# A change to a kernel

A Trainium2 kernel in raw Bass. Each change is traced through the code before it is run; then its result is given, and at the end why.

## The inputs

From the reference program:

~~~python
kernel_name = 'mk_adaln_d1_jaxref_r8_02bd31'
~~~

The reference program's inputs, by name, type and shape:

~~~text
L0_attn_x: float32 [8, 512, 128]
L0_attn_Wq: float32 [128, 128]
L0_attn_Wk: float32 [128, 128]
L0_attn_Wv: float32 [128, 256]
L0_attn_Wg: float32 [128, 256]
L0_attn_gk_w1: float32 [128, 16]
L0_attn_gk_w2: float32 [16, 128]
L0_attn_gk_b: float32 [128]
L0_attn_Wo: float32 [256, 128]
L0_attn_rms_w: float32 [64]
L0_ffn_router_w: float32 [8, 128]
L0_ffn_w1: float32 [8, 512, 128]
L0_ffn_w2: float32 [8, 128, 512]
L0_c: float32 [8, 128]
L0_wmod: float32 [128, 768]
~~~

## The kernel

This version passes the check below. Parts that the changes do not touch are left out, as marked.

~~~python
from contextlib import ExitStack
import numpy as np
import concourse.bass as bass
from concourse import mybir
F32 = mybir.dt.float32
F32R = mybir.dt.float32r
I32, U32 = mybir.dt.int32, mybir.dt.uint32
ALU = mybir.AluOpType
ACT = mybir.ActivationFunctionType
AX = mybir.AxisListType
P = 128
B, T, D = 8, 512, 128
H, HK, HV = 4, 32, 64
DK, DV = H * HK, H * HV
LR = 16
C = T // P
SUB = 32
NS = P // SUB
E, HID = 8, 512
KH = HID // P
# ... lines 21 to 25 left out
N = B * T
TOP = 2
BT = 256
BH = BT // P
REG = N + BT
SPARE = E * REG
# ... lines 32 to 38 stand in the diff
RW = D + 2
def build_program(nc, x, cT, wmod, wq, wk, wvg, gk_w1, gk_w2, gk_b, wo, rms_w, rwT, w1T, w2T, out):
    rows_dram = nc.dram_tensor("expert_rows", (ROWS, RW), F32, kind="Internal").ap()
    y_dram = nc.dram_tensor("expert_out", (TOP * N, D), F32, kind="Internal").ap()
    with ExitStack() as ctx:
        def sb(name, shape, dt=F32):
            return ctx.enter_context(nc.sbuf_tensor(name, shape, dt))
# ... lines 46 to 51 left out
        Id = sb("Id", [P, P])
        X = sb("X", [P, B, C, D])
        GBr = sb("GBr", [P, B, D])
        Count = sb("Count", [P, C + 1, E])
        PadP = sb("PadP", [P, 1])
# ... lines 57 to 66 stand in the diff
        Wvg = sa("Wvg", [P, 2 * DV])
        W1k, W2k = sa("W1k", [P, LR]), sa("W2k", [LR, DK])
        Gb = sa("Gb", [P, 1])
        Wo = sa("Wo", [P, 2, D])
# ... lines 71 to 74 left out
        Ones = sa("Ones", [P, P])
# ... lines 76 to 80 left out
        RegE = sa("RegE", [P, E])
        Jn = sa("Jn", [P, NBLK])
# ... lines 83 to 86 left out
        Rows = [sa(f"Rows{u}", [P, 4, D]) for u in range(2)]
        St6 = sa("St6", [P, 2, C, 6])
        Pad = sa("Pad", [P, 1])
        MV = sa("MV", [P, 2, C, 2])
        LnV, Rstd = sa("LnV", [P, 2, C]), sa("Rstd", [P, 2, C])
# ... lines 92 to 100 stand in the diff
        Decay = sa("Decay", [P, C])
        KT = sa("KT", [P, C, NS, P])
        KE = sa("KE", [P, C, P])
        QE = sa("QE", [P, T])
        WoR = QE[:, 0:2 * D].rearrange("p (j d) -> p j d", j=2)
        QB = sa("QB", [P, H, T])
        QS = sa("QS", [P, T])
        VG = sa("VG", [P, C, DV])
        Sg = [sa(f"Sg{u}", [P, C, DV]) for u in range(2)]
        KEt = sa("KEt", [P, 3, P])
        PT = [sa(f"PT{i}", [P, H, P]) for i in range(2)]
        S = [sa(f"S{c}", [P, DV]) for c in range(3)]
        Stmp = sa("Stmp", [P, 2, DV])
        Sgn = Stmp[:].rearrange("p a v -> p (a v)").rearrange("p (j d) -> p j d", j=4)
        O = sa("O", [P, C, DV])
# ... lines 116 to 122 stand in the diff
        Rk = sa("Rk", [P, 2, C, E, E])
        Sm = sa("Sm", [P, 4, C, E])
        Sel = sa("Sel", [P, C, E])
        Sel2 = sa("Sel2", [P, TOP, C, E])
        Pick = sa("Pick", [P, 2, TOP, C, E])
        Slot = sa("Slot", [P, TOP, C])
        SlotI = [sa(f"SlotI{u}", [P, TOP, C], U32) for u in range(2)]
# ... lines 130 to 149 stand in the diff
                 "ket sc_ps pt ds_ps s_tmp s_st o_ps o_sb sq ms lnms rms onrm ogat at_ps at_g x2 bn2 mv2 lnv2 rstd2 "
# ... lines 151 to 157 stand in the diff
            if isinstance(value, int) and value <= 0:
                return
            eng.wait_ge(s[name], value)
        block = ctx.enter_context(nc.Block())
        def last(b):
            return isinstance(b, int) and b == B - 1
        def output_gate(eng, ops, b, u):
            wait(eng, "o_sb", 2 * b + 2)
            wait(eng, "sq", b + 1)
            wait(eng, "vg", C * b + C)
# ... lines 168 to 174 stand in the diff
            ops.tensor_tensor(H2[:], H2[:], Rows[u][:, 2:3, :].to_broadcast([P, C, D]), ALU.mult).then_inc(s["h2"], 1)
            wait(eng, "h2", 2 * b + 1)
# ... lines 177 to 183 stand in the diff
            def turn(t, parity):
                for name, k in steps:
                    if not isinstance(t, int) or 0 <= t + k < B:
                        piece[name](t + k, (parity + k) % 2)
            first = max(behind + START, 2 - ahead)
            pairs = (B - 1 - ahead - first) // 2
            for t in range(-ahead, first):
                turn(t, t % 2)
# ... lines 192 to 199 stand in the diff
                    a(j + 2, (r + 2) % RING, turn + (r + 2) // RING)
# ... lines 201 to 215 stand in the diff
        def result(eng, ops, b, n, names):
            added, scaled, done = names
            eng.wait_ge(s[f"y_in{b}"], 16 * TOP)
            ops.tensor_tensor(Y[:, b, 0, :, :], Y[:, b, 0, :, :], Y[:, b, 1, :, :], ALU.add).then_inc(s[added], 1)
# ... lines 220 to 224 left out
        def _(sp):
# ... lines 226 to 238 left out
            sp.dma_start(W2[:], w2T.rearrange("p e (k d) -> p e k d", k=KH)).then_inc(s["w2_in"], 16)
            with sp.Fori(0, E - 1) as e:
                wait(sp, "w_lo", e + 1)
                sp.dma_start(Stage[:, 0, :], w1T[:, bass.ds(e + 1, 1), :].rearrange("p o n -> p (o n)")).then_inc(s["stage"], 16)
# ... lines 243 to 271 stand in the diff
            yv = y_dram.rearrange("(k b c p) d -> p b k c d", p=P, c=C, b=B)
            for b in range(B):
                for k in range(TOP):
                    sp.dma_start(Y[:, b, k, :, :], yv[:, b, k, :, :]).then_inc(s[f"y_in{b}"], 16)
# ... lines 276 to 284 left out
        def _(pool):
# ... lines 286 to 317 left out
                nc.gpsimd.tensor_tensor(PadP[:], Id[:, 0:1], Id[:, 0:1], ALU.mult).then_inc(s["held"], 1)
# ... lines 319 to 330 left out
                nc.gpsimd.tensor_tensor(W1[:, b, 1, :], Stage[:, 0, :], W1[:, b, 0, :].bitcast(F32), ALU.subtract).then_inc(s["w_lo"], 1)
            def gate_output(b, u):
                if not last(b):
                    output_gate(pool, nc.gpsimd, b, u)
            def project(b, u):
                if not last(b):
                    add_attention(pool, nc.gpsimd, b)
            def rows(b, u):
# ... lines 339 to 345 stand in the diff
                wait(pool, "w01", b + 1)
                carry_wait()
                for k in range(TOP):
                    for c in range(C):
# ... lines 350 to 369 stand in the diff
        @block.scalar
        def _(act):
            nc.scalar.preload_act_table_set("natural_log_exp_and_others")
# ... lines 373 to 388 left out
            def norm1(b, u):
                rstd(b, 0, "mv1", "lnv1", "rstd1")
            def norm2(b, u):
                rstd(b, 1, "mv2", "lnv2", "rstd2")
            def transpose(b, u):
                wait(act, "cols", 2)
                wait(act, "xT1", b + 1)
                nc.scalar.activation(HT[:], psT[:], ACT.Identity, scale=Cols[:, 1, bass.ds(b, 1)],
# ... lines 397 to 403 stand in the diff
                nc.scalar.mul(Q[:], pjB[:], float(HK ** -0.5)).then_inc(s["q_sb"], 1)
            def gates(b, u):
                wait(act, "gl_ps", b + 1)
                wait(act, "cum", b)
                nc.scalar.activation(GL[:], pjA[:], ACT.Identity, bias=Gb[:]).then_inc(s["gl_sb"], 1)
            def keys_copy(b, u):
# ... lines 410 to 468 left out
            def gb_rows(b, u):
                wait(act, "rows_fin", b + 1)
                nc.scalar.copy(GBr[:, b, :], Rows[u][:, 3, :]).then_inc(s["gb_row"], 1)
            def rms(b, u):
                wait(act, "ms", b + 1)
                nc.scalar.activation(Ms[:, 1, :], Ms[:, 0, :], ACT.Ln, scale=1.0 / HV, bias=EpsC[:]).then_inc(s["lnms"], 1)
                wait(act, "lnms", b + 1)
# ... lines 476 to 502 stand in the diff
                    wait(act, "h_ps", j * HB + (n + 1))
                    if n == 0:
                        wait(act, "y_ps", j - 1)
                    nc.scalar.activation(G[r % 2][:, k, :], psH[r % 2][n][:].rearrange("p (k t) -> p k t", k=KB),
                                         ACT.Gelu).then_inc(s["gelu"], 1)
# ... lines 508 to 515 stand in the diff
            dve.wait_ge(s["silu_act"], 3)
            v.scalar_tensor_tensor(SC[:, 3, :], CT[:], 0.0, SC[:, 2, :], ALU.min, ALU.subtract).then_inc(s["silu_dve"], 1)
            dve.wait_ge(s["silu_act"], 4)
            v.tensor_tensor(SilC[:], CT[:], SC[:, 3, :], ALU.mult).then_inc(s["silu_dve"], 1)
# ... lines 520 to 559 left out
                v.scalar_tensor_tensor(GL[:], GL[:], 0.0, Ln1[:], ALU.min, ALU.subtract).then_inc(s["g16"], 1)
# ... lines 561 to 599 left out
            def scores(b, u):
                wait(dve, "rows_ps", b)
                v.tensor_copy(SilB[:], SilC[:, bass.ds(b, 1)].to_broadcast([P, P])).then_inc(s["silu_b"], 1)
            def state(b, u):
# ... lines 604 to 609 stand in the diff
                for c in (1, 2):
                    wait(dve, "s_tmp", 2 * b + c)
                    wait(dve, "s_st", 3 * b + c)
                    v.scalar_tensor_tensor(S[c][:], S[c - 1][:], Decay[:, c:c + 1], Stmp[:, c - 1, :],
                                           ALU.mult, ALU.add).then_inc(s["s_st"], 1)
            def output(b, u):
# ... lines 616 to 630 left out
            def rms_norm(b, u):
# ... lines 632 to 634 left out
                wait(dve, "rms", b + 1)
                v.tensor_tensor(O[:].rearrange("p c (h v) -> p (c h) v", h=H), O[:].rearrange("p c (h v) -> p (c h) v", h=H),
                                Ms[:, 1, :].rearrange("p (n o) -> p n o", o=1).to_broadcast([P, C * H, HV]), ALU.mult).then_inc(s["onrm"], 1)
            def project(b, u):
# ... lines 639 to 645 stand in the diff
            def rows(b, u):
                wait(dve, f"scat{u}", (b - u) * (16 * TOP * C // 2))
                v.tensor_copy(HR[u][:, :, :, D:D + 1].rearrange("p k c o -> p k (c o)").bitcast(I32), Place[:, b, :, :]).then_inc(s["row_id"], 1)
            def logits(b, u):
# ... lines 650 to 652 left out
            def logits_copy(b, u):
# ... lines 654 to 661 left out
                v.tensor_reduce(R1[:, 0, :], LG[:], axis=AX.X, op=ALU.max).then_inc(s["route"], 1)
# ... lines 663 to 665 left out
                v.tensor_tensor(rk[1], rk[1], bf, ALU.mult).then_inc(s["route"], 1)
# ... lines 667 to 670 left out
                v.tensor_tensor(rk[0], rk[0], rk[1], ALU.add).then_inc(s["route"], 1)
# ... lines 672 to 690 left out
                v.tensor_reduce(R1[:, 1, :], Sm[:, 1, :, :], axis=AX.X, op=ALU.add).then_inc(s["route"], 1)
# ... lines 692 to 702 left out
                v.tensor_tensor(pick[0], sel2, flat(Sm[:, 3, :, :]), ALU.mult).then_inc(s["route"], 1)
# ... lines 704 to 707 left out
            def slots(b, u):
# ... lines 709 to 713 left out
                v.tensor_tensor(Sm[:, 0, :, :], psT[:, 2 * C * E:3 * C * E].rearrange("p (c e) -> p c e", c=C),
                                RegE[:].rearrange("p (o e) -> p o e", o=1).to_broadcast([P, C, E]), ALU.add).then_inc(s["slot"], 1)
                wait(dve, "slot", b + 1)
                v.tensor_tensor(pick[1], sel2, flat(Sm[:, 0, :, :]), ALU.mult).then_inc(s["route"], 1)
                wait(dve, "route", 9 * b + 8)
# ... lines 719 to 761 stand in the diff
                                    min_val=0, max_val=E - 1)
                v.tensor_copy(W1b[r % 2][:], W1[:, bass.ds(at, 1), :, :].rearrange("p o a n -> p (o a) n")).then_inc(s["w1_b"], 1)
                wait(dve, "xt_ps", j + 1)
# ... lines 765 to 778 stand in the diff
        @block.tensor
        def _(pe):
            mm = nc.tensor.matmul
            pe.wait_ge(s["wmod_in"], 16)
            pe.wait_ge(s["silu_dve"], 2)
            for j in range(2):
                ins = mm(psT[:, j * B:(j + 1) * B], Wmod[:, j * D:(j + 1) * D], SilC[:], start=True, stop=True)
# ... lines 786 to 788 left out
            def transpose(b, u):
                wait(pe, "xhat1", C * b + C)
                wait(pe, "rows", b)
                for c in range(C):
                    ins = nc.tensor.transpose(psT[:, c * P:(c + 1) * P], Xh[:, c, :], Id[:])
                ins.then_inc(s["xT1"], 1)
            def query(b, u):
                pe.wait_ge(s["proj_in"], 96)
                wait(pe, "hT", b + 1)
                wait(pe, "vg", C * b)
                mm(pjA[0:LR, :], W1k[:], HT[:], start=True, stop=True).then_inc(s["uT_ps"], 1)
            def query_q(b, u):
# ... lines 801 to 807 stand in the diff
            def values(b, u, c):
                if c == 0:
# ... lines 810 to 841 left out
            def scores(b, u):
                wait(pe, "ktil", (NS + 1) * b + NS + 1)
                wait(pe, "s_tmp", 2 * b)
                for c in range(3):
                    ins = nc.tensor.transpose(psK[:, c * P:(c + 1) * P], KE[:, c, :], Id[:])
                ins.then_inc(s["ket_ps"], 1)
# ... lines 848 to 853 stand in the diff
                wait(pe, "vg", C * b + C)
                for c in range(3):
                    ds = psD[:, c * DV:(c + 1) * DV] if c < 2 else psK[:, 0:DV]
                    ins = mm(ds, KEt[:, c, :], VG[:, c, 0:DV], start=True, stop=True)
# ... lines 858 to 865 stand in the diff
            def project(b, u):
                wait(pe, "wo_fin", 1)
                wait(pe, "oT", 2 * b + 2)
                wait(pe, "o_sb", 2 * b + 2)
                for c in range(C):
                    for j in range(2):
                        ins = mm(psO[:, c * P:(c + 1) * P], OT[:, j, c * P:(c + 1) * P], Wo[:, j, :],
                                 start=(j == 0), stop=(j == 1))
                ins.then_inc(s["at_ps"], 1)
            def logits(b, u):
# ... lines 876 to 879 left out
                for c in range(C):
                    ins = nc.tensor.transpose(psT[:, c * P:(c + 1) * P], H2[:, c, :], Id[:])
                ins.then_inc(s["xT2"], 1)
            def logits_mm(b, u):
                wait(pe, "h2T", b + 1)
                wait(pe, "attn_in", 64)
                for c in range(C):
                    ins = mm(psT[:, c * E:(c + 1) * E], H2T[:, c * P:(c + 1) * P], Rw[:], start=True, stop=True)
                ins.then_inc(s["lg_ps"], 1)
# ... lines 889 to 923 stand in the diff
                wait(pe, "w1_b", j + 1)
                wait(pe, "gelu", (j - 1) * HB)
                for n in range(HB):
                    for i in range(KB):
                        k = n * KB + i
                        o = psH[r % 2][n][:, i * BT:(i + 1) * BT]
                        w1 = [W1b[r % 2][:, part, k * P:(k + 1) * P] for part in range(2)]
                        mm(o, w1[0], XThi[r % 2][:], start=True, stop=False)
                        mm(o, w1[0], XTlo[r % 2][:], start=False, stop=False)
                        ins = mm(o, w1[1], XThi[r % 2][:], start=False, stop=True)
# ... lines 934 to 948 stand in the diff
    from concourse.bass_utils import run_bass_kernel_spmd
# ... lines 950 to 976 left out
~~~

## The check

Each version is built for the chip and then run in the instruction-level simulator with its race detector on. The run must end, and the outputs must be finite and agree with the reference within bounds. A version can fail by a data race, a semaphore race, a deadlock, NaN or inf, wrong values, a read of memory that it has not written, or a refusal by the build. The simulator fills memory that was never written with NaN and refuses most reads of bytes that still belong to an earlier tile. The race detector takes semaphore waits and drains, with what follows from them, as order. Queue order serves between TensorE's matmuls and transposes, except in the row-tile case below; on another engine it does not order a compute instruction's write after an earlier compute instruction's read, whatever the distance. It also counts as data races, when nothing orders them, two engines on one PSUM bank and 32-partition quadrant, reads included; two matmuls from different row tiles of one tiling mode into one bank and quadrant; and two Pool instructions in which different Q7 cores both read or both write the same 16 partitions, the cores being counted from each operand's start partition. A wait on an engine's compute instruction covers its earlier compute instructions. Most reads of SBUF or PSUM bytes last written under another tensor's name are refused, padding included.

## Change 1, to the kernel above

~~~diff
--- before.py
+++ after.py
@@ -32,7 +32,11 @@
 ROWS = SPARE + BT
 RING = 4
 NBLK = (TOP * N + E * (BT - 1)) // BT
-TURNS = (NBLK - 2) // RING
+EARLY = B - 2
+EB = 16
+LATE = NBLK - EB
+assert EB % RING == 0 and EB * BT <= TOP * T * EARLY - E * (BT - 1) + BT - 1
+TURNS = (LATE - 2) // RING
 POOL_OUT = (1, 5)
 DVE_OUT = tuple(b for b in range(B) if b not in POOL_OUT)
 START = 1
@@ -57,10 +61,17 @@
         PadRow = sb("PadRow", [P, BH, RW])
         Tab = sb("Tab", [P, 2, NBLK], I32)
         PadAt = sb("PadAt", [P, E], I32)
+        XR = [sb(f"XR{r}", [P, BH, RW]) for r in range(RING)]
+        Ids = [sb(f"Ids{r}", [P, BH, 2], U32) for r in range(RING)]
+        W1b = [sb(f"W1b{u}", [P, 2, HID], F32R) for u in range(2)]
+        XThi = [sb(f"XThi{u}", [P, BT], F32R) for u in range(2)]
+        XTlo = [sb(f"XTlo{u}", [P, BT], F32R) for u in range(2)]
+        G = [sb(f"G{u}", [P, KH, BT]) for u in range(2)]
+        YS = [sb(f"YS{r}", [P, BH, D]) for r in range(RING)]
         a_ctx = ExitStack()
         def sa(name, shape, dt=F32):
             return a_ctx.enter_context(nc.sbuf_tensor(name, shape, dt))
-        Stage = sa("Stage", [P, 2, HID])
+        Stage = sa("Stage", [P, 1, HID])
         Wmod = sa("Wmod", [P, MODS * D])
         CT = sa("CT", [P, B])
         Wq, Wk = sa("Wq", [P, DK]), sa("Wk", [P, DK])
@@ -92,9 +103,9 @@
         Xh = sa("Xh", [P, C, D])
         HT = sa("HT", [P, T])
         H2T = sa("H2T", [P, T])
-        UT = sa("UT", [LR, T])
         Q, K = sa("Q", [P, T]), sa("K", [P, C, P])
         GL, Ln1 = sa("GL", [P, T]), sa("Ln1", [P, T])
+        UT = Ln1[0:LR, :]
         Cum = sa("Cum", [P, C, NS, SUB])
         ExpQ = sa("ExpQ", [P, 2, T])
         ExpB = sa("ExpB", [P, T])
@@ -116,7 +127,7 @@
         Ms = sa("Ms", [P, 2, C * H])
         OT = sa("OT", [P, 2, T])
         Sq = OT[:].rearrange("p j t -> p (j t)").rearrange("p (c v) -> p c v", c=C)
-        At = sa("At", [P, C, D])
+        At = Stmp[:].rearrange("p a v -> p (a v)").rearrange("p (c d) -> p c d", c=C)
         H2 = sa("H2", [P, C, D])
         HR = [sa(f"HR{u}", [P, TOP, C, RW]) for u in range(2)]
         LG = sa("LG", [P, C, E])
@@ -130,20 +141,18 @@
         R1 = sa("R1", [P, 4, C])
         Nb = sa("Nb", [P, 4, E])
         NbI = sa("NbI", [P, 2, E], I32)
-        Le = Stage[:].rearrange("p a n -> p (a n)")[:, 0:2 * NBLK * E].rearrange("p (a j e) -> p a j e", a=2, e=E)
-        Bl = sa("Bl", [P, 4, NBLK])
+        Le = Stage[:].rearrange("p a n -> p (a n)")[:, 0:2 * LATE * E].rearrange("p (a j e) -> p a j e", a=2, e=E)
+        Bl = sa("Bl", [P, 4, LATE])
+        NbE = sa("NbE", [P, 6, E])
+        LeE = Stage[:].rearrange("p a n -> p (a n)")[:, 0:2 * EB * E].rearrange("p (a j e) -> p a j e", a=2, e=E)
+        BlE = sa("BlE", [P, 4, EB])
         a_ctx.close()
-        XR = [sb(f"XR{r}", [P, BH, RW]) for r in range(RING)]
-        Ids = [sb(f"Ids{r}", [P, BH, 2], U32) for r in range(RING)]
-        W1b = [sb(f"W1b{u}", [P, 2, HID], F32R) for u in range(2)]
-        XThi = [sb(f"XThi{u}", [P, BT], F32R) for u in range(2)]
-        XTlo = [sb(f"XTlo{u}", [P, BT], F32R) for u in range(2)]
-        G = [sb(f"G{u}", [P, KH, BT]) for u in range(2)]
-        YS = [sb(f"YS{r}", [P, BH, D]) for r in range(RING)]
         Y = sb("Y", [P, B, TOP, C, D])
         psA = [bank(f"ps{i}") for i in range(8)]
         psT, pjA, pjB, psS0, psS1, psK, psD, psO = psA
-        psX, psH, psY = (psA[0], psA[7]), (psA[1:3], psA[3:5]), psA[5:7]
+        psX, psY = psS1[:, 0:BT], psS0[:, 0:BT]
+        psH = ((pjA, pjB), (psK, psD))
+        CNT = 3 * C * E
         names = ("c_in wmod_in proj_in attn_in ident_a ident const silu_b cols_ps cols rows_ps rows rows_used rows_mul "
                  "rows_fin wo_fin bn1 mv1 lnv1 rstd1 xhat1 xT1 hT uT_ps uT q_ps q_sb gl_ps gl_sb k_ps k_sb vg_ps abs1 "
                  "ex1 ln1 g16 cum difk difq expk expq expb ktil qe hmask qblk qs ket_ps "
@@ -151,7 +160,7 @@
                  "xhat2 h2 xT2 h2T lg_ps lg row_h row_id rk4 sh ex sel sel2 carry count pos_ps slot w01 slotu scat0 scat1 "
                  "stage w2_in w_hi w_lo cnt_ps tab_row tab_e pad_at padrow pads table gb_row decay xt_ps xt_hi xt_lo h_ps "
                  "gelu w1_b y_ps ys0 ys1 ysum ygb yfin ysum_p ygb_p yfin_p out_dma silu_act silu_dve rk01 rows_ab oT_ps held "
-                 "xin0 xin1 route ids xblk0 xblk1 xblk2 xblk3 ysc0 ysc1 ysc2 ysc3 xin2 vg oT ").split()
+                 "cnt_e cnt_sb xin0 xin1 route ids xblk0 xblk1 xblk2 xblk3 ysc0 ysc1 ysc2 ysc3 xin2 vg oT ").split()
         names += [f"y_in{b}" for b in range(B)]
         s = {n: sem(n) for n in names}
         def wait(eng, name, value):
@@ -168,7 +177,7 @@
             ops.tensor_tensor(O[:], O[:], Sg[u][:], ALU.mult).then_inc(s["ogat"], 1)
         def add_attention(eng, ops, b):
             wait(eng, "at_g", b + 1)
-            ops.tensor_tensor(X[:, b, :, :], X[:, b, :, :], At[:], ALU.add).then_inc(s["x2"], 1)
+            ops.tensor_tensor(X[:, b, :, :], X[:, b, :, :], At, ALU.add).then_inc(s["x2"], 1)
         def modulate(eng, ops, b, u):
             wait(eng, "xhat2", b * C + C)
             wait(eng, "rows_fin", b + 1)
@@ -177,7 +186,7 @@
             ops.tensor_tensor(H2[:], H2[:], Rows[u][:, 1:2, :].to_broadcast([P, C, D]), ALU.add).then_inc(s["h2"], 1)
         def part(piece, which):
             return lambda b, u: piece(b, u, which)
-        def pipeline(eng, order, **piece):
+        def pipeline(eng, order, drain, blocks, **piece):
             steps = [(word[:-2], int(word[-2:])) for word in order.split()]
             assert sorted(n for n, k in steps) == sorted(piece)
             ahead, behind = max(k for n, k in steps), -min(k for n, k in steps)
@@ -192,8 +201,17 @@
             with eng.Fori(0, pairs) as i:
                 for j in range(2):
                     turn(i * 2 + (first + j), (first + j) % 2)
-            for t in range(first + 2 * pairs, B + behind):
+            for t in range(first + 2 * pairs, B - 1):
                 turn(t, t % 2)
+            rest = [(name, b) for name, k in steps for b in range(B - 1 + k, B)]
+            done = [word.split(":") for word in drain.split() if ":" in word]
+            assert sorted(rest) == sorted((name, int(b)) for name, b in done)
+            for word in drain.split():
+                if ":" in word:
+                    name, b = word.split(":")
+                    piece[name](int(b), int(b) % 2)
+                else:
+                    blocks(word)
         def block_pipeline(a, b, c):
             def step(j, r, turn, rest):
                 if rest >= 2:
@@ -201,15 +219,21 @@
                 if rest >= 1:
                     b(j + 1, (r + 1) % RING, turn + (r + 1) // RING)
                 c(j, r, turn)
-            a(0, 0, 0)
-            a(1, 1, 0)
-            b(0, 0, 0)
-            return step
+            def early(word):
+                if word == "fill":
+                    a(0, 0, 0)
+                    a(1, 1, 0)
+                    b(0, 0, 0)
+                    return
+                first, _, end = word.partition("-")
+                for j in range(int(first), int(end or first) + 1):
+                    step(j, j % RING, j // RING, 2)
+            return step, early
         def run_blocks(eng, step):
             with eng.Fori(0, TURNS) as i:
                 for r in range(RING):
-                    step(i * RING + r, r, i, 2)
-            for j in range(TURNS * RING, NBLK):
+                    step(i * RING + (EB + r), r, i + EB // RING, 2)
+            for j in range(EB + TURNS * RING, NBLK):
                 step(j, j % RING, j // RING, NBLK - 1 - j)
         def nothing(j, r, turn):
             pass
@@ -243,29 +267,31 @@
             sp.wait_ge(s["padrow"], 2)
             pad = PadRow[:]
             sp.dma_start(rows_dram[SPARE:SPARE + BT, :].rearrange("(j p) d -> p j d", p=P), pad).then_inc(s["pads"], 16)
+            def first_row(j):
+                return sp.value_load(Tab[0:1, 0, j:j + 1] if isinstance(j, int) else Tab[0:1, 0, bass.ds(j, 1)], min_val=0, max_val=SPARE)
+            def load(at, r):
+                sp.dma_start(XR[r][:], rows_dram[bass.ds(at, BT), :].rearrange("(j p) d -> p j d", p=P)).then_inc(s[f"xblk{r}"], 16)
+            def next_load(j, r):
+                wait(sp, "xt_ps", j + (1 - RING))
+                wait(sp, "ids", j + (1 - RING))
+                load(first_row(j), r)
+            for u in range(2):
+                sp.wait_ge(s[f"scat{u}"], 16 * TOP * C * EARLY // 2)
+            sp.wait_ge(s["tab_row"], 1)
+            for j in range(EB):
+                next_load(j, j % RING)
             sp.wait_ge(s["pad_at"], 1)
             for e in range(E):
                 at = sp.value_load(PadAt[0:1, e:e + 1], min_val=e * REG, max_val=e * REG + N)
                 sp.dma_start(rows_dram[bass.ds(at, BT), :].rearrange("(j p) d -> p j d", p=P), pad).then_inc(s["pads"], 16)
-            def first_row(j):
-                return sp.value_load(Tab[0:1, 0, j:j + 1] if isinstance(j, int) else Tab[0:1, 0, bass.ds(j, 1)], min_val=0, max_val=SPARE)
-            def load(at, r):
-                sp.dma_start(XR[r][:], rows_dram[bass.ds(at, BT), :].rearrange("(j p) d -> p j d", p=P)).then_inc(s[f"xblk{r}"], 16)
-            sp.wait_ge(s["tab_row"], 1)
-            rows = [first_row(r) for r in range(RING)]
             sp.wait_ge(s["pads"], 16 * (E + 1))
             for u in range(2):
                 sp.wait_ge(s[f"scat{u}"], 16 * TOP * C * B // 2)
-            for r in range(RING):
-                load(rows[r], r)
-            def next_load(j, r):
-                wait(sp, "xt_ps", j + (1 - RING))
-                wait(sp, "ids", j + (1 - RING))
-                load(first_row(j), r)
-            with sp.Fori(0, NBLK // RING - 1) as i:
+            sp.wait_ge(s["tab_row"], 2)
+            with sp.Fori(0, LATE // RING) as i:
                 for r in range(RING):
-                    next_load(i * RING + (RING + r), r)
-            for j in range(NBLK // RING * RING, NBLK):
+                    next_load(i * RING + (EB + r), r)
+            for j in range(EB + LATE // RING * RING, NBLK):
                 next_load(j, j % RING)
             for r in range(RING):
                 sp.wait_ge(s[f"ysc{r}"], 16 * BH * len(range(r, NBLK, RING)))
@@ -339,7 +365,7 @@
                 if not last(b):
                     modulate(pool, nc.gpsimd, b, u)
             def scatter(b, u):
-                wait(pool, "held", b)
+                wait(pool, "held", b + 6 if last(b) else b)
                 wait(pool, "slotu", b + 1)
                 wait(pool, "row_h", TOP * b + TOP)
                 wait(pool, "row_id", b + 1)
@@ -350,20 +376,22 @@
                         nc.gpsimd.indirect_dma_start(
                             rows_dram, bass.IndirectOffsetOnAxis(ap=SlotI[u][:, k, c:c + 1], axis=0), HR[u][:, k, c, :], None,
                             bounds_check=ROWS - 1, oob_is_err=False).then_inc(s[f"scat{u}"], 16)
-            pipeline(pool, (
-                "p1_keys+1 p1_starts+1 p2_project+0 p3_scatter-1 p3_rows+0 p2_weights+1 "
-                "p2_outgate+1"),
-                     p1_keys=keys, p1_starts=queries_start, p2_weights=low_parts, p2_outgate=gate_output,
-                     p2_project=project, p3_rows=rows, p3_scatter=scatter)
             def c(j, r, turn):
-                wait(pool, "held", j + B)
+                wait(pool, "held", j + B if not isinstance(j, int) or j >= 6 else j + B - 1)
                 wait(pool, f"ys{r % 2}", turn * (BH * RING // 2) + (r // 2 + 1) * BH)
                 carry_wait()
                 for half in range(BH):
                     nc.gpsimd.indirect_dma_start(
                         y_dram, bass.IndirectOffsetOnAxis(ap=Ids[r][:, half, 0:1], axis=0), YS[r][:, half, :], None,
                         bounds_check=TOP * N - 1, oob_is_err=False).then_inc(s[f"ysc{r}"], 16)
-            run_blocks(pool, block_pipeline(nothing, nothing, c))
+            step, early = block_pipeline(nothing, nothing, c)
+            pipeline(pool, (
+                "p1_keys+1 p1_starts+1 p2_project+0 p3_scatter-1 p3_rows+0 p2_weights+1 "
+                "p2_outgate+1"),
+                     "p2_project:7 p3_scatter:6 p3_rows:7 0-5 p3_scatter:7 6-15", early,
+                     p1_keys=keys, p1_starts=queries_start, p2_weights=low_parts, p2_outgate=gate_output,
+                     p2_project=project, p3_rows=rows, p3_scatter=scatter)
+            run_blocks(pool, step)
             pool.wait_ge(s["gb_row"], B)
             for n, b in enumerate(POOL_OUT):
                 result(pool, nc.gpsimd, b, n, ("ysum_p", "ygb_p", "yfin_p"))
@@ -397,7 +425,8 @@
                                      bias=Cols[:, 0, bass.ds(b, 1)]).then_inc(s["hT"], 1)
             def query(b, u):
                 wait(act, "uT_ps", b + 1)
-                nc.scalar.copy(UT[:], pjA[0:LR, :]).then_inc(s["uT"], 1)
+                wait(act, "g16", b)
+                nc.scalar.copy(UT, pjA[0:LR, :]).then_inc(s["uT"], 1)
             def query_copy(b, u):
                 wait(act, "q_ps", b + 1)
                 wait(act, "qs", b)
@@ -476,27 +505,13 @@
                 nc.scalar.activation(Ms[:, 1, :], Ms[:, 1, :], ACT.Exp, scale=-0.5).then_inc(s["rms"], 1)
             def output_transpose(b, u, j):
                 wait(act, "oT_ps", 2 * b + j + 1)
-                nc.scalar.copy(OT[:, j, :], (psS0, psS1)[j][:]).then_inc(s["oT"], 1)
+                nc.scalar.copy(OT[:, j, :], ((psT, psO) if last(b) else (psS0, psS1))[j][:]).then_inc(s["oT"], 1)
             def logits(b, u):
                 wait(act, "xT2", b + 1)
                 nc.scalar.copy(H2T[:], psT[:]).then_inc(s["h2T"], 1)
             def rank(b, u):
                 wait(act, "sh", b + 1)
                 nc.scalar.activation(Sm[:, 1, :, :], Sm[:, 0, :, :], ACT.Exp).then_inc(s["ex"], 1)
-            pipeline(act, (
-                "p2_keysT+0 p1_norm+1 p2_rows+0 p2_weights+0 p1_transpose+1 "
-                "p2_output01+0 p1_rank+1 p1_query+1 p3_norm-1 p1_gates+1 p1_keycopy+1 p1_loggates+1 "
-                "p2_output23+0 p2_squares+0 p1_values01+1 p3_logits-1 p2_gbrow+0 p1_values23+1 p2_rms+0 "
-                "p1_differences+1 p1_decays+1 p2_transpose0+0 p2_transpose1+0 p1_starts+1 p3_rank-1 "
-                "p1_keys+1"),
-                     p1_norm=norm1, p1_transpose=transpose, p1_rank=query, p1_query=query_copy, p1_gates=gates,
-                     p1_keycopy=keys_copy, p1_loggates=log_gates, p1_values01=part(values, range(0, 2)),
-                     p1_values23=part(values, range(2, 4)), p1_differences=differences, p1_decays=decays,
-                     p1_starts=decays_start, p1_keys=keys,
-                     p2_keysT=scores, p2_rows=modulation, p2_weights=state, p2_output01=part(output, 0),
-                     p2_output23=part(output, 1), p2_squares=squares, p2_gbrow=gb_rows, p2_rms=rms,
-                     p2_transpose0=part(output_transpose, 0), p2_transpose1=part(output_transpose, 1),
-                     p3_norm=norm2, p3_logits=logits, p3_rank=rank)
             def b(j, r, turn):
                 for n in range(HB):
                     k = slice(n * KB, (n + 1) * KB)
@@ -508,8 +523,31 @@
             def a(j, r, turn):
                 wait(act, "xt_ps", j + 1)
                 wait(act, "h_ps", j * HB - HB)
-                nc.scalar.copy(XThi[r % 2][:], psX[r % 2][:, 0:BT]).then_inc(s["xt_hi"], 1)
-            run_blocks(act, block_pipeline(a, b, nothing))
+                nc.scalar.copy(XThi[r % 2][:], psX).then_inc(s["xt_hi"], 1)
+            step, early_blocks = block_pipeline(a, b, nothing)
+            def early(word):
+                if word in ("exp", "gelu"):
+                    nc.scalar.preload_act_table_set({"exp": "natural_log_exp_and_others", "gelu": "gelu_and_others"}[word])
+                else:
+                    early_blocks(word)
+            pipeline(act, (
+                "p2_keysT+0 p1_norm+1 p2_rows+0 p2_weights+0 p1_transpose+1 "
+                "p2_output01+0 p1_rank+1 p1_query+1 p3_norm-1 p1_gates+1 p1_keycopy+1 p1_loggates+1 "
+                "p2_output23+0 p2_squares+0 p1_values01+1 p3_logits-1 p2_gbrow+0 p1_values23+1 p2_rms+0 "
+                "p1_differences+1 p1_decays+1 p2_transpose0+0 p2_transpose1+0 p1_starts+1 p3_rank-1 "
+                "p1_keys+1"),
+                     "p2_keysT:7 p2_rows:7 p2_weights:7 p2_output01:7 p3_norm:6 p2_output23:7 p2_squares:7 p3_logits:6 "
+                     "p2_gbrow:7 p2_rms:7 p3_rank:6 gelu fill 0 p2_transpose0:7 p2_transpose1:7 1 2 exp p3_norm:7 gelu 3 "
+                     "p3_logits:7 4 5 exp p3_rank:7 gelu 6-15", early,
+                     p1_norm=norm1, p1_transpose=transpose, p1_rank=query, p1_query=query_copy, p1_gates=gates,
+                     p1_keycopy=keys_copy, p1_loggates=log_gates, p1_values01=part(values, range(0, 2)),
+                     p1_values23=part(values, range(2, 4)), p1_differences=differences, p1_decays=decays,
+                     p1_starts=decays_start, p1_keys=keys,
+                     p2_keysT=scores, p2_rows=modulation, p2_weights=state, p2_output01=part(output, 0),
+                     p2_output23=part(output, 1), p2_squares=squares, p2_gbrow=gb_rows, p2_rms=rms,
+                     p2_transpose0=part(output_transpose, 0), p2_transpose1=part(output_transpose, 1),
+                     p3_norm=norm2, p3_logits=logits, p3_rank=rank)
+            run_blocks(act, step)
         @block.vector
         def _(dve):
             v = nc.vector
@@ -604,6 +642,7 @@
                 wait(dve, "ds_ps", b + 1)
                 v.tensor_tensor(S[0][:], psD[:, 0:DV], hm, ALU.mult).then_inc(s["s_st"], 1)
                 wait(dve, "rows_used", b)
+                wait(dve, "x2", b)
                 for c in (1, 2):
                     v.tensor_tensor(Stmp[:, c - 1, :], psD[:, DV:2 * DV] if c == 1 else psK[:, 0:DV], hm,
                                     ALU.mult).then_inc(s["s_tmp"], 1)
@@ -639,7 +678,7 @@
                 wait(dve, "at_ps", b + 1)
                 wait(dve, "x2", b)
                 wait(dve, "rows_used", b + 1)
-                v.tensor_tensor(At[:], psO[:].rearrange("p (c d) -> p c d", c=C), Rows[u][:, 0:1, :].to_broadcast([P, C, D]),
+                v.tensor_tensor(At, psO[:].rearrange("p (c d) -> p c d", c=C), Rows[u][:, 0:1, :].to_broadcast([P, C, D]),
                                 ALU.mult).then_inc(s["at_g"], 1)
                 if last(b):
                     add_attention(dve, v, b)
@@ -719,43 +758,62 @@
                 v.tensor_reduce(Slot[:].rearrange("p k c -> p (k c)"), pickr[1], axis=AX.X, op=ALU.add).then_inc(s["route"], 1)
                 wait(dve, "route", 9 * b + 9)
                 v.tensor_copy(SlotI[u][:], Slot[:]).then_inc(s["slotu"], 1)
-            pipeline(dve, (
-                "p1_stats+1 p2_mask0+0 p1_norm+1 p2_mask1+0 p2_state+0 p3_stats-1 p2_rows+0 p2_rowgates+0 "
-                "p3_norm-1 p2_mask2+0 p3_places-1 p2_mask3+0 p1_loggates+1 p1_sums+1 p3_rows-1 "
-                "p1_differences+1 p2_squares+0 p1_diffq+1 p2_rms+0 p3_logits-1 p1_keys01+1 p1_keys23+1 "
-                "p3_rank-1 p1_keysend+1 p3_counts-1 p2_project+0 p3_softmax-1 p3_slots-1 p2_silu+1"),
-                     p1_stats=stats1, p1_norm=norm1, p1_loggates=values, p1_sums=sums, p1_differences=differences,
-                     p1_diffq=differences_q, p1_keys01=part(keys, range(0, 2)), p1_keys23=part(keys, range(2, 4)),
-                     p1_keysend=keys_end, p2_silu=scores, p2_mask0=part(masked, 0),
-                     p2_mask1=part(masked, 1), p2_state=state, p2_rows=output, p2_rowgates=row_gates,
-                     p2_mask2=part(masked, 2), p2_mask3=part(masked, 3),
-                     p2_squares=rms, p2_rms=rms_norm, p2_project=project, p3_stats=stats2, p3_norm=norm2,
-                     p3_places=rows, p3_rows=logits, p3_logits=logits_copy, p3_rank=rank, p3_counts=counts,
-                     p3_softmax=softmax, p3_slots=slots)
+                if isinstance(b, int) and b == EARLY - 1:
+                    wait(dve, "cnt_e", 1)
+                    v.tensor_copy(NbE[:, 0, :], psT[:, CNT:CNT + E]).then_inc(s["cnt_sb"], 1)
+                    wait(dve, "cnt_sb", 1)
             chain = [0]
             def link(ins):
                 chain[0] += 1
                 ins.then_inc(s["table"], 1)
                 dve.wait_ge(s["table"], chain[0])
-            dve.wait_ge(s["cnt_ps"], 1)
-            dve.wait_ge(s["w_lo"], E)
-            link(v.tensor_copy(Nb[:, 0, :], psT[:, 0:E]))
-            v.tensor_tensor(PadAt[:], Nb[:, 0, :], RegE[:], ALU.add).then_inc(s["pad_at"], 1)
-            link(v.tensor_scalar(NbI[:, 0, :], Nb[:, 0, :], float(BT - 1), None, ALU.add))
-            link(v.tensor_scalar(NbI[:, 1, :], NbI[:, 0, :], BT.bit_length() - 1, None, ALU.logical_shift_right))
-            link(v.tensor_copy(Nb[:, 1, :], NbI[:, 1, :]))
-            link(v.tensor_tensor_scan(Nb[:, 2, :], Ones[:, 0:E], Nb[:, 1, :], 0.0, ALU.mult, ALU.add))
-            ends = Nb[:, 2, :].rearrange("p (o e) -> p o e", o=1).to_broadcast([P, NBLK, E])
-            jn = Jn[:].rearrange("p (j o) -> p j o", o=1).to_broadcast([P, NBLK, E])
-            link(v.tensor_tensor(Le[:, 0, :, :], ends, jn, ALU.is_le))
-            link(v.tensor_reduce(Bl[:, 0, :], Le[:, 0, :, :], axis=AX.X, op=ALU.add))
-            v.tensor_scalar(Tab[:, 1, :], Bl[:, 0, :], float(E - 1), None, ALU.min).then_inc(s["tab_e"], 1)
-            link(v.tensor_tensor(Le[:, 1, :, :], Le[:, 0, :, :], Nb[:, 1, :].rearrange("p (o e) -> p o e", o=1).to_broadcast([P, NBLK, E]), ALU.mult))
-            link(v.tensor_reduce(Bl[:, 1, :], Le[:, 1, :, :], axis=AX.X, op=ALU.add))
-            link(v.tensor_tensor(Bl[:, 2, :], Jn[:], Bl[:, 1, :], ALU.subtract))
-            link(v.tensor_scalar(Bl[:, 3, :], Bl[:, 0, :], float(REG), None, ALU.mult))
-            link(v.scalar_tensor_tensor(Bl[:, 0, :], Bl[:, 2, :], float(BT), Bl[:, 3, :], ALU.mult, ALU.add))
-            v.tensor_scalar(Tab[:, 0, :], Bl[:, 0, :], float(SPARE), None, ALU.min).then_inc(s["tab_row"], 1)
+            def early_table():
+                dve.wait_ge(s["w_lo"], E)
+                f, ends = NbE[:, 1, :], NbE[:, 2, :]
+                link(v.tensor_copy(NbI[:, 0, :], NbE[:, 0, :]))
+                link(v.tensor_scalar(NbI[:, 1, :], NbI[:, 0, :], BT.bit_length() - 1, None, ALU.logical_shift_right))
+                link(v.tensor_copy(f, NbI[:, 1, :]))
+                link(v.tensor_tensor_scan(ends, Ones[:, 0:E], f, 0.0, ALU.mult, ALU.add))
+                over = lambda a: a.rearrange("p (o e) -> p o e", o=1).to_broadcast([P, EB, E])
+                jn = Jn[:, 0:EB].rearrange("p (j o) -> p j o", o=1).to_broadcast([P, EB, E])
+                link(v.tensor_tensor(LeE[:, 0, :, :], over(ends), jn, ALU.is_le))
+                link(v.tensor_reduce(BlE[:, 0, :], LeE[:, 0, :, :], axis=AX.X, op=ALU.add))
+                v.tensor_copy(Tab[:, 1, 0:EB], BlE[:, 0, :]).then_inc(s["tab_e"], 1)
+                link(v.tensor_tensor(LeE[:, 1, :, :], LeE[:, 0, :, :], over(f), ALU.mult))
+                link(v.tensor_reduce(BlE[:, 1, :], LeE[:, 1, :, :], axis=AX.X, op=ALU.add))
+                link(v.tensor_tensor(BlE[:, 2, :], Jn[:, 0:EB], BlE[:, 1, :], ALU.subtract))
+                link(v.tensor_scalar(BlE[:, 3, :], BlE[:, 0, :], float(REG), None, ALU.mult))
+                v.scalar_tensor_tensor(Tab[:, 0, 0:EB], BlE[:, 2, :], float(BT), BlE[:, 3, :], ALU.mult, ALU.add).then_inc(s["tab_row"], 1)
+                dve.wait_ge(s["tab_e"], 1)
+            def late_table():
+                took, before, ahead = NbE[:, 3, :], NbE[:, 4, :], NbE[:, 5, :]
+                link(v.tensor_scalar(took, NbE[:, 2, :], float(EB), None, ALU.min))
+                link(v.tensor_tensor(before, NbE[:, 2, :], NbE[:, 1, :], ALU.subtract))
+                link(v.tensor_scalar(before, before, float(EB), None, ALU.min))
+                link(v.tensor_tensor(took, took, before, ALU.subtract))
+                dve.wait_ge(s["cnt_ps"], 1)
+                link(v.tensor_copy(Nb[:, 0, :], psT[:, CNT:CNT + E]))
+                v.tensor_tensor(PadAt[:], Nb[:, 0, :], RegE[:], ALU.add).then_inc(s["pad_at"], 1)
+                link(v.tensor_scalar(NbI[:, 0, :], Nb[:, 0, :], float(BT - 1), None, ALU.add))
+                link(v.tensor_scalar(NbI[:, 1, :], NbI[:, 0, :], BT.bit_length() - 1, None, ALU.logical_shift_right))
+                link(v.tensor_copy(Nb[:, 1, :], NbI[:, 1, :]))
+                link(v.tensor_copy(ahead, Nb[:, 1, :]))
+                link(v.tensor_tensor(ahead[:, 0:E - 1], Nb[:, 1, 0:E - 1], took[:, 1:E], ALU.subtract))
+                link(v.tensor_tensor(Nb[:, 2, :], Nb[:, 1, :], took, ALU.subtract))
+                link(v.tensor_tensor_scan(Nb[:, 3, :], Ones[:, 0:E], Nb[:, 2, :], 0.0, ALU.mult, ALU.add))
+                over = lambda a: a.rearrange("p (o e) -> p o e", o=1).to_broadcast([P, LATE, E])
+                jn = Jn[:, 0:LATE].rearrange("p (j o) -> p j o", o=1).to_broadcast([P, LATE, E])
+                link(v.tensor_tensor(Le[:, 0, :, :], over(Nb[:, 3, :]), jn, ALU.is_le))
+                link(v.tensor_reduce(Bl[:, 0, :], Le[:, 0, :, :], axis=AX.X, op=ALU.add))
+                v.tensor_scalar(Tab[:, 1, EB:], Bl[:, 0, :], float(E - 1), None, ALU.min).then_inc(s["tab_e"], 1)
+                link(v.tensor_tensor(Le[:, 1, :, :], Le[:, 0, :, :], over(ahead), ALU.mult))
+                link(v.tensor_reduce(Bl[:, 1, :], Le[:, 1, :, :], axis=AX.X, op=ALU.add))
+                link(v.tensor_tensor(Bl[:, 2, :], Jn[:, 0:LATE], Bl[:, 1, :], ALU.subtract))
+                link(v.tensor_scalar(Bl[:, 2, :], Bl[:, 2, :], took[:, 0:1], float(BT), ALU.add, ALU.mult))
+                link(v.tensor_scalar(Bl[:, 3, :], Bl[:, 0, :], float(REG), None, ALU.mult))
+                link(v.tensor_tensor(Bl[:, 1, :], Bl[:, 2, :], Bl[:, 3, :], ALU.add))
+                v.tensor_scalar(Tab[:, 0, EB:], Bl[:, 1, :], float(SPARE), None, ALU.min).then_inc(s["tab_row"], 1)
+                dve.wait_ge(s["tab_e"], 2)
             def a(j, r, turn):
                 wait(dve, "h_ps", j * HB - HB)
                 at = dve.value_load(Tab[0:1, 1, j:j + 1] if isinstance(j, int) else Tab[0:1, 1, bass.ds(j, 1)],
@@ -765,14 +823,39 @@
                 wait(dve, f"ysc{r}", turn * (16 * BH))
                 v.tensor_copy(Ids[r][:], XR[r][:, :, D:RW].bitcast(U32)).then_inc(s["ids"], 1)
                 wait(dve, "xt_hi", j + 1)
-                v.tensor_tensor(XTlo[r % 2][:], psX[r % 2][:, 0:BT], XThi[r % 2][:].bitcast(F32), ALU.subtract).then_inc(s["xt_lo"], 1)
+                v.tensor_tensor(XTlo[r % 2][:], psX, XThi[r % 2][:].bitcast(F32), ALU.subtract).then_inc(s["xt_lo"], 1)
             def c(j, r, turn):
                 wait(dve, "y_ps", j + 1)
-                y = psY[r % 2][:, 0:BT].rearrange("p (h d) -> p h d", h=BH)
+                y = psY.rearrange("p (h d) -> p h d", h=BH)
                 for half in range(BH):
                     v.tensor_scalar(YS[r][:, half, :], y[:, half, :], Ids[r][:, half, 1:2].bitcast(F32), None,
                                     ALU.mult).then_inc(s[f"ys{r % 2}"], 1)
-            run_blocks(dve, block_pipeline(a, nothing, c))
+            step, early_blocks = block_pipeline(a, nothing, c)
+            def early(word):
+                if word == "table":
+                    early_table()
+                elif word == "table2":
+                    late_table()
+                else:
+                    early_blocks(word)
+            pipeline(dve, (
+                "p1_stats+1 p2_mask0+0 p1_norm+1 p2_mask1+0 p2_state+0 p3_stats-1 p2_rows+0 p2_rowgates+0 "
+                "p3_norm-1 p2_mask2+0 p3_places-1 p2_mask3+0 p1_loggates+1 p1_sums+1 p3_rows-1 "
+                "p1_differences+1 p2_squares+0 p1_diffq+1 p2_rms+0 p3_logits-1 p1_keys01+1 p1_keys23+1 "
+                "p3_rank-1 p1_keysend+1 p3_counts-1 p2_project+0 p3_softmax-1 p3_slots-1 p2_silu+1"),
+                     "p2_mask0:7 p2_mask1:7 p2_state:7 p3_stats:6 p2_rows:7 p2_rowgates:7 p3_norm:6 p2_mask2:7 p3_places:6 "
+                     "p2_mask3:7 table p3_rows:6 p2_squares:7 p3_logits:6 p3_rank:6 p3_counts:6 fill p2_rms:7 p3_softmax:6 "
+                     "p3_slots:6 0 1 p2_project:7 p3_stats:7 2 p3_norm:7 3 p3_places:7 p3_rows:7 4 p3_logits:7 p3_rank:7 "
+                     "p3_counts:7 5 p3_softmax:7 p3_slots:7 table2 6-15", early,
+                     p1_stats=stats1, p1_norm=norm1, p1_loggates=values, p1_sums=sums, p1_differences=differences,
+                     p1_diffq=differences_q, p1_keys01=part(keys, range(0, 2)), p1_keys23=part(keys, range(2, 4)),
+                     p1_keysend=keys_end, p2_silu=scores, p2_mask0=part(masked, 0),
+                     p2_mask1=part(masked, 1), p2_state=state, p2_rows=output, p2_rowgates=row_gates,
+                     p2_mask2=part(masked, 2), p2_mask3=part(masked, 3),
+                     p2_squares=rms, p2_rms=rms_norm, p2_project=project, p3_stats=stats2, p3_norm=norm2,
+                     p3_places=rows, p3_rows=logits, p3_logits=logits_copy, p3_rank=rank, p3_counts=counts,
+                     p3_softmax=softmax, p3_slots=slots)
+            run_blocks(dve, step)
             dve.wait_ge(s["gb_row"], B)
             for n, b in enumerate(DVE_OUT):
                 result(dve, v, b, n, ("ysum", "ygb", "yfin"))
@@ -801,7 +884,7 @@
                 mm(pjB[:], Wq[:], HT[:], start=True, stop=True).then_inc(s["q_ps"], 1)
             def gates(b, u):
                 wait(pe, "uT", b + 1)
-                mm(pjA[:], W2k[:], UT[:], start=True, stop=True).then_inc(s["gl_ps"], 1)
+                mm(pjA[:], W2k[:], UT, start=True, stop=True).then_inc(s["gl_ps"], 1)
             def gates_k(b, u):
                 wait(pe, "q_sb", b + 1)
                 mm(pjB[:], Wk[:], HT[:], start=True, stop=True).then_inc(s["k_ps"], 1)
@@ -848,6 +931,8 @@
             def modulation(b, u):
                 wait(pe, "silu_b", b + 1)
                 wait(pe, "slot", b - 1)
+                if isinstance(b, int) and b == EARLY + 1:
+                    wait(pe, "cnt_sb", 1)
                 mm(psT[:], SilB[:], Wmod[:, 2 * D:6 * D], start=True, stop=True).then_inc(s["rows_ps"], 1)
             def state(b, u):
                 wait(pe, "ket", b + 1)
@@ -858,8 +943,10 @@
                 ins.then_inc(s["ds_ps"], 1)
             def output_transpose(b, u):
                 wait(pe, "onrm", b + 1)
+                if last(b):
+                    wait(pe, "slot", b)
                 wait(pe, "pt", C * b + C)
-                for j, ps in enumerate((psS0, psS1)):
+                for j, ps in enumerate((psT, psO) if last(b) else (psS0, psS1)):
                     for c in range(C):
                         ins = nc.tensor.transpose(ps[:, c * P:(c + 1) * P], O[:, c, j * P:(j + 1) * P], Id[:])
                     ins.then_inc(s["oT_ps"], 1)
@@ -889,35 +976,19 @@
             def rank(b, u):
                 wait(pe, "lg", b + 1)
                 wait(pe, "count", b * C + C)
+                if isinstance(b, int) and b in (EARLY - 1, B - 1):
+                    mm(psT[:, CNT:CNT + E], Ones[:], Count[:, C, :], start=True, stop=True).then_inc(s["cnt_e" if b < B - 1 else "cnt_ps"], 1)
                 pos = psT[:, 2 * C * E:3 * C * E]
                 mm(pos, Earlier[:], Sel[:].rearrange("p c e -> p (c e)"), start=True, stop=False)
                 mm(pos, Ones[:], Count[:, 0:C, :].rearrange("p c e -> p (c e)"), start=False, stop=True).then_inc(s["pos_ps"], 1)
-            pipeline(pe, (
-                "p1_transpose+1 p2_chunk1+0 p1_rank+1 p1_query+1 p1_gates+1 p1_keys+1 p2_score2+0 "
-                "p2_score3+0 p2_chunk2+0 p2_chunk3+0 p3_transpose-1 p1_values0+1 p1_values1+1 "
-                "p1_values2+1 p1_values3+1 p3_logits-1 p2_transpose+0 p2_project+0 p2_keysT+1 p3_rank-1 "
-                "p2_score0+1 p2_score1+1 p2_rows+1 p2_state+1 p2_chunk0+1"),
-                     p1_transpose=transpose, p1_rank=query, p1_query=query_q, p1_gates=gates, p1_keys=gates_k,
-                     p1_values0=part(values, 0), p1_values1=part(values, 1), p1_values2=part(values, 2),
-                     p1_values3=part(values, 3), p2_keysT=scores, p2_score0=part(score, 0), p2_score1=part(score, 1),
-                     p2_rows=modulation, p2_state=state, p2_chunk0=part(chunk, 0), p2_chunk1=part(chunk, 1),
-                     p2_score2=part(score, 2), p2_score3=part(score, 3), p2_chunk2=part(chunk, 2),
-                     p2_chunk3=part(chunk, 3), p2_transpose=output_transpose, p2_project=project,
-                     p3_transpose=logits, p3_logits=logits_mm, p3_rank=rank)
-            pe.wait_ge(s["slot"], B)
-            mm(psT[:, 0:E], Ones[:], Count[:, C, :], start=True, stop=True).then_inc(s["cnt_ps"], 1)
-            pe.wait_ge(s["tab_e"], 1)
-            pe.wait_ge(s["w_lo"], E)
-            pe.wait_ge(s["w2_in"], 16)
-            pe.wait_ge(s["at_g"], B)
             def expert(j):
                 at = Tab[0:1, 1, j:j + 1] if isinstance(j, int) else Tab[0:1, 1, bass.ds(j, 1)]
                 return pe.value_load(at, min_val=0, max_val=E - 1)
             def a(j, r, turn):
                 wait(pe, f"xblk{r}", turn * 16 + 16)
-                wait(pe, "xt_lo", j - 1)
+                wait(pe, "xt_lo", j)
                 for half in range(BH):
-                    ins = nc.tensor.transpose(psX[r % 2][:, half * P:(half + 1) * P], XR[r][:, half, 0:D], Id[:])
+                    ins = nc.tensor.transpose(psX[:, half * P:(half + 1) * P], XR[r][:, half, 0:D], Id[:])
                 ins.then_inc(s["xt_ps"], 1)
             def b(j, r, turn):
                 wait(pe, "xt_lo", j + 1)
@@ -934,15 +1005,40 @@
                     ins.then_inc(s["h_ps"], 1)
             def c(j, r, turn):
                 e = expert(j)
-                wait(pe, f"ys{r % 2}", turn * (BH * RING // 2) + r // 2 * BH)
+                wait(pe, f"ys{(r + 1) % 2}", turn * (BH * RING // 2) + (r + 1) // 2 * BH)
                 wait(pe, "gelu", j * HB + HB)
                 for half in range(BH):
                     t = slice(half * P, (half + 1) * P)
                     for k in range(KH):
                         w2 = W2[:, bass.ds(e, 1), k, :].rearrange("p o d -> p (o d)")
-                        ins = mm(psY[r % 2][:, half * D:(half + 1) * D], G[r % 2][:, k, t], w2, start=(k == 0), stop=(k == KH - 1))
+                        ins = mm(psY[:, half * D:(half + 1) * D], G[r % 2][:, k, t], w2, start=(k == 0), stop=(k == KH - 1))
                 ins.then_inc(s["y_ps"], 1)
-            run_blocks(pe, block_pipeline(a, b, c))
+            step, early_blocks = block_pipeline(a, b, c)
+            def early(word):
+                if word == "fill":
+                    pe.wait_ge(s["tab_e"], 1)
+                    pe.wait_ge(s["w_lo"], E)
+                    pe.wait_ge(s["w2_in"], 16)
+                    pe.wait_ge(s["pt"], C * B)
+                    pe.wait_ge(s["vg"], C * B)
+                    pe.wait_ge(s["s_st"], 3 * B)
+                early_blocks(word)
+            pipeline(pe, (
+                "p1_transpose+1 p2_chunk1+0 p1_rank+1 p1_query+1 p1_gates+1 p1_keys+1 p2_score2+0 "
+                "p2_score3+0 p2_chunk2+0 p2_chunk3+0 p3_transpose-1 p1_values0+1 p1_values1+1 "
+                "p1_values2+1 p1_values3+1 p3_logits-1 p2_transpose+0 p2_project+0 p2_keysT+1 p3_rank-1 "
+                "p2_score0+1 p2_score1+1 p2_rows+1 p2_state+1 p2_chunk0+1"),
+                     "p2_chunk1:7 p2_score2:7 p2_score3:7 p2_chunk2:7 p2_chunk3:7 p3_transpose:6 p3_logits:6 p3_rank:6 "
+                     "fill 0 p2_transpose:7 1 p2_project:7 2 3 p3_transpose:7 4 p3_logits:7 5 p3_rank:7 6-15", early,
+                     p1_transpose=transpose, p1_rank=query, p1_query=query_q, p1_gates=gates, p1_keys=gates_k,
+                     p1_values0=part(values, 0), p1_values1=part(values, 1), p1_values2=part(values, 2),
+                     p1_values3=part(values, 3), p2_keysT=scores, p2_score0=part(score, 0), p2_score1=part(score, 1),
+                     p2_rows=modulation, p2_state=state, p2_chunk0=part(chunk, 0), p2_chunk1=part(chunk, 1),
+                     p2_score2=part(score, 2), p2_score3=part(score, 3), p2_chunk2=part(chunk, 2),
+                     p2_chunk3=part(chunk, 3), p2_transpose=output_transpose, p2_project=project,
+                     p3_transpose=logits, p3_logits=logits_mm, p3_rank=rank)
+            pe.wait_ge(s["tab_e"], 2)
+            run_blocks(pe, step)
 _INS = ["x", "cT", "wmod", "wq", "wk", "wvg", "gk_w1", "gk_w2", "gk_b", "wo", "rms_w", "rwT", "w1T", "w2T"]
 def kernel(**inputs):
     import concourse.bacc as bacc
~~~

### Trace

1. Hunks in order.
- Constants: `EARLY` = 6, `EB` = 16, `NBLK` = (8192+2040)//256 = 39, `LATE` = 23, `TURNS` = 21//4 = 5.
- `XR`, `Ids`, `W1b`, `XThi`, `XTlo`, `G`, `YS` are allocated before the `a_ctx` scope; `Stage` shrinks to [P,1,512].
- `UT` becomes `Ln1[0:LR, :]`; `At` becomes a view of `Stmp`.
- `Le`, `Bl` sized by `LATE`; new `NbE`, `LeE`, `BlE`.
- `psX` = `psS1[:, 0:BT]`, `psY` = `psS0[:, 0:BT]`, `psH` = (pjA, pjB), (psK, psD); `CNT` = 96.
- New semaphores `cnt_e`, `cnt_sb`.
- `pipeline` gains a drain list; `block_pipeline` returns `early`; `run_blocks` starts at block 16.
- SP: 16 early loads, then pads, then late loads.
- Pool: `held` thresholds, drain list.
- ACT: `g16` wait, `OT` source for b=7, table preloads.
- DVE: `x2` wait, early count copy, `early_table`, `late_table`.
- PE: `cnt_sb` and `slot` waits, count matmul inside `rank`, single `psX`/`psY` waits, waits at `fill`.

2. Indices and asserts. The assert reads 4096 <= 6144−2040+255 = 4359 and holds. The loop covers blocks 16..35, the tail 36..38. SP loops `LATE // RING` = 5 times over 16..35, then 36..38: 39 loads. `Le` needs 2·23·8 = 368 floats and `LeE` 256, both within the 512 of `Stage`. The drain sets match `rest`: names with −1 give b=6,7, names with +0 give b=7, names with +1 give nothing; Pool's list has project:7, scatter:6, rows:7, scatter:7.

3. SBUF. The moved buffers add 4160 (`XR`) + 64 + 8192 + 2048 + 2048 + 8192 + 4096 = 28800 bytes per partition to the attention phase. Savings are 2048 each for `Stage`, `UT`, `At`; net growth is about 22.6 KiB. The declarations of `W1`, `W2` and others are left out, so the total cannot be formed. `Y` (32768 bytes) overlays the `a_ctx` region; SP loads it only after all `ysc` counts, which follow DVE's `c(38)`.

4. `UT` in `Ln1`. Can ACT's copy overwrite `Ln1` under DVE's read? The read is the `scalar_tensor_tensor(GL, GL, 0.0, Ln1)` that increments `g16`; `wait(act, "g16", b)` covers batch b−1. Can the next `Ln1` write pass PE's read of `UT`? ACT runs `p1_gates` (waits `gl_ps` b+1, the matmul that reads `UT`) before `p1_loggates`. Both directions are ordered.

5. `At` in `Stmp`. DVE `state(b)` writes `Stmp` after `wait(dve, "x2", b)`, which covers the read of `At` for b−1. `project(b)` writes `At` after `rows_used` b+1 (the `Sgn` users). DVE's own reads of `Stmp` in the `s_st` instructions need a wait too: `S[2]` feeds chunk 3, whose output reaches `onrm`, `oT` and `at_ps` b+1, which `project` waits on. The chunk lines are left out.

6. Early count. `behind` = 1, `ahead` = 1, `first` = 2, `pairs` = 2: turns 2..5 are looped and turn 6 is static, so `rank(5)` and `slots(5)` get integer b. PE order in turn 6 is `p3_rank` (5) then `p2_rows` (7). The count matmul with `start=True` comes before the `pos` group, so it clears no open group's bits; columns 96..103 are disjoint from `pos` (64..95) and logits (0..31). DVE's copy follows `pos_ps` through `slots`. The next PE write to psT is `modulation(7)`, held by `cnt_sb` 1. Can `Count` be rewritten by `counts(6)` under that matmul? DVE has passed `cnt_e` by then.

7. psT at b=7. `output_transpose(7)` waits `slot` 7, DVE's read of `pos` for b=6; `h2T`, `lg` for b=6 were waited earlier on PE. `p3_transpose:7` follows `project(7)`, which waits `oT` 16. psO for b=7: `onrm` 8 follows `squares`, which on ACT come after both output copies; `sq` increments on an ACT instruction behind them. After `rank(7)` PE writes psT no more, and ACT's last read precedes `h2T` 8. `late_table` reads columns 96..103 after `cnt_ps`.

8. Banks taken at `fill`. PE waits `pt` 32 (scores in psS0/psS1), `vg` 32 (pjA/pjB readers for values), `s_st` 24 (DVE's psD and psK reads precede those increments). ACT's `KEt` copy from psK precedes `ket`, waited in `state(7)`. The psS0/psS1 copies for b=6 are covered by `oT` 14 in `project(6)`.

9. Single `psX`, `psY`. PE `a(j)` waits `xt_lo` j; `XTlo(j−1)` follows `xt_hi` j, so both readers are finished and ACT and DVE never overlap on the bank. PE `c(j)` thresholds: j=0 gives `ys1` 0; j=1 gives `ys0` 2; j=2 gives `ys1` 2; j=3 gives `ys0` 4; j=4 (turn 1) gives `ys1` 4. Each equals both halves of block j−1.

10. Early DRAM reads. SP waits `scat0`, `scat1` at 128·6/2 = 384, batches 0..5. Can batch 6's increments fill `scat0` early? Batch 6 is issued after batch 4 completed only if `HR[0]` reuse holds it: `row_id` 7 follows DVE's `wait scat0 (6−0)·64` = 384. For `scat1`, batch 7 likewise needs 384. The thresholds are exact. Early blocks read only full blocks below `f·256` ≤ count after batch 5; batches 6 and 7 scatter to higher slots. Pads start at the final count, beyond every early row. Early loads leave padding unread.

11. Tables. `Tab[:, 0, 0:EB]` and `Tab[:, 1, 0:EB]` are written to I32 from exact integers; since Σf ≥ 17 > 15, the expert index stays ≤ 7. Late start for expert e: j − Σ_{e'<e}(nb−took_{e'+1}) + took_0 = j − Σ(nb−took) + took_e, the correct offset. With all eight experts past, 8·REG = `SPARE`, and the `min` clamps it. `LeE` overwrites `Stage` after `w_lo` 8. `NbI`, `before` and `ahead` rewrites each follow a `link` wait. `tab_e` 2 is waited by PE and DVE, `tab_row` 2 by SP.

12. `held`. `carry_wait` raises it once per scatter or `c`. Scatters 0..6 give 7; `c(0..5)` wait 7..12; `scatter(7)` waits 13; `c(6)` waits 14 = 6+8. The counts are consecutive.

13. Deadlock in the drain. PE `fill` needs `tab_e` 1: DVE `table` follows `mask3:7`, fed by PE `score3:7` before it. DVE `fill` needs `xt_ps` 2; PE first does `rank:6`, needing DVE `counts:6`, which precedes DVE `fill`. ACT `fill` follows `rank:6`. PE `transpose:7` needs `slot` 7 from `slots:6`, before DVE `0`. DVE step 1 needs `y_ps` 2: PE step 1 follows `transpose:7` and needs ACT `b(1)` plus ACT `a(2)`, and DVE `a(2)` and `c(0)` from DVE step 0; ACT step 1 follows the `oT` copies, which PE has fed. DVE step 2 does `a(4)`, waiting `ysc0` 32: Pool `c(0)` follows `scatter:6`, needing `slotu` 7, done. PE `transpose:7` of H2 needs DVE `norm:7`, after ACT `norm:7`, after DVE `stats:7`; all precede step 3. Pool `scatter:7` sits after `c(5)`; DVE `slots:7` follows DVE step 5, and `a(7)` needs only `c(3)`. DVE steps 14, 15 do `a(16)`, `a(17)`, needing late loads: SP needs `xt_ps` 12, `pad_at`, scat 512, `tab_row` 2, all reachable earlier. No cycle appears.

14. Weighing. No printed line shows a certain fault. The open risks are the SBUF total (step 3), which would be a build refusal, and unseen readers of the reused banks. The riskiest new access is PE's write into `psX`, `psH` at `fill`, closed by the `pt`, `vg` and `s_st` waits, and `Stmp` shared with `At`, closed by `wait(dve, "x2", b)`. The version is expected to pass.

Verdict before the run: it passes the check (chance of passing: 62 in 100).

### Result

The version passed the check. It also gave the right result on a Trainium2 chip.

## Why change 1 passed

A near version failed with a data race:

~~~text
PsumBankConflict: PSUM bank conflict (core 0): Activation READ(ps4) and the earlier PE WRITE(ps4) both use PSUM bank 4, partitions 0-31, and nothing orders them: the earlier instruction is PE instruction #657 and engine Activation is only synchronized with PE instructions through #641.
Prior Instruction I-5129 :  PE Matmult out=[dt.float32@ps4_set+256:[[512, 128], [1, 128]]] in=[dt.float32@W2_set:R[PE_tmp_5127][[4096, 128], [1, 128]], dt.float32@G0_set+768:[[1024, 128], [1, 128]]] start_tensor_calc=False stop_tensor_calc=True tile_size=(128, 128) tile_position=(0, 0) 
[cut]
~~~

From that version to this one (the hunks that bear on the fault; 6 others are left out):

~~~diff
--- before.py
+++ after.py
@@ -151,5 +151,5 @@
         psA = [bank(f"ps{i}") for i in range(8)]
         psT, pjA, pjB, psS0, psS1, psK, psD, psO = psA
-        psX, psY = psS1[:, 0:BT], psS1[:, BT:2 * BT]
+        psX, psY = psS1[:, 0:BT], psS0[:, 0:BT]
         psH = ((pjA, pjB), (psK, psD))
         CNT = 3 * C * E
@@ -506,5 +506,5 @@
             def output_transpose(b, u, j):
                 wait(act, "oT_ps", 2 * b + j + 1)
-                nc.scalar.copy(OT[:, j, :], (psS0, psO if last(b) else psS1)[j][:]).then_inc(s["oT"], 1)
+                nc.scalar.copy(OT[:, j, :], ((psT, psO) if last(b) else (psS0, psS1))[j][:]).then_inc(s["oT"], 1)
             def logits(b, u):
                 wait(act, "xT2", b + 1)
@@ -944,6 +944,8 @@
             def output_transpose(b, u):
                 wait(pe, "onrm", b + 1)
+                if last(b):
+                    wait(pe, "slot", b)
                 wait(pe, "pt", C * b + C)
-                for j, ps in enumerate((psS0, psO if last(b) else psS1)):
+                for j, ps in enumerate((psT, psO) if last(b) else (psS0, psS1)):
                     for c in range(C):
                         ins = nc.tensor.transpose(ps[:, c * P:(c + 1) * P], O[:, c, j * P:(j + 1) * P], Id[:])
~~~

The weakest place is the bank assignment of the early expert blocks. In `step(j)` PE issues `a(j + 2)` (transposes into `psX`), `b(j + 1)`, then `c(j)` (matmuls into `psY`). ScalarE's `nc.scalar.copy(XThi[r % 2][:], psX)` for block j+2 waits on `xt_ps` j+3 and an older `h_ps`. PE's `c(j)` waits on `ys` and on `gelu` of block j, issued before that copy. Nothing orders the copy against the matmuls of `c(j)`.

`psX, psY = psS1[:, 0:BT], psS0[:, 0:BT]` makes this harmless: banks 4 and 3. The near version had `psY = psS1[:, BT:2 * BT]`. Its message shows a matmul of `G0` and `W2` into `ps4_set+256`, so `c` of an even block, likely 0; the reader is likely the `XThi` copy. The gap from #641 to #657 is 16, which fits 12 matmuls of `b` plus 4 of `c`.

The rule is in the Trainium skill, "PSUM — Partial Sum Buffer", and the message agrees: two engines on one bank and quadrant collide even at disjoint columns. The near version on a chip: not run. Before the change `psX` and `psY` had banks of their own. Freeing `psS0` and `psS1` moved the last batch's transposes to `(psT, psO)`, behind `wait(pe, "slot", b)`; the near version had moved only the second half, to `psO`.

The trace in hindsight. Steps 8 and 9 decided it: the waits at `fill` and the recounted `xt_lo` and `ys` thresholds hold. Step 9 checked `psX` and `psY` separately and did not ask what orders ScalarE's `psX` copy against PE's `psY` matmuls; separate banks make that safe.

Step 13 is false in "SP needs `xt_ps` 12" for blocks 16 and 17: `j + (1 - RING)` gives 13 and 14; 12 belongs to block 15. Step 3 is false in "about 22.6 KiB": 28800 less 3 times 2048 is 22656 bytes, about 22.1 KiB, or 22.3 KiB with `NbE`.

Steps 3, 5, 8 and 12 rested on left-out lines (SBUF declarations, chunk code, bank readers, `carry_wait`). The result settles that SBUF fits and that the detector found no unordered reader of the reused banks or of `Stmp`.

To carry over. When a change packs or reassigns PSUM buffers of a software pipeline, list the bank of each buffer and, for every bank, check each ScalarE or VectorE read against the matmuls of the other stages issued around it; disjoint columns of one bank and quadrant do not separate two engines.
